# A change to a kernel

A Trainium2 kernel in raw Bass for eight cores. Each change is traced through the code before it is run; then its result is given, and at the end why.

## The inputs

From the reference program:

~~~python
kernel_name = 'mk_adaln_d1_jaxref_2048_6e315a'
~~~

The reference program's inputs, by name, type and shape, before any split over the cores:

~~~text
L0_attn_x: float32 [8, 2048, 2048]
L0_attn_Wq: float32 [2048, 2048]
L0_attn_Wk: float32 [2048, 2048]
L0_attn_Wv: float32 [2048, 2048]
L0_attn_Wo: float32 [2048, 2048]
L0_ffn_router_weight: float32 [8, 2048]
L0_ffn_gate_up_proj: float32 [8, 2816, 2048]
L0_ffn_down_proj: float32 [8, 2048, 1408]
L0_ffn_sh_gate_w: float32 [5632, 2048]
L0_ffn_sh_up_w: float32 [5632, 2048]
L0_ffn_sh_down_w: float32 [2048, 5632]
L0_ffn_shared_gate_w: float32 [1, 2048]
L0_c: float32 [8, 2048]
L0_wmod: float32 [2048, 12288]
~~~

## The kernel

This version passes the check below. Parts that the changes do not touch are left out, as marked.

~~~python
import contextlib
import numpy as np
import concourse.bass as bass
import concourse.mybir as mybir
from concourse.bass_utils import run_bass_kernel_spmd
F32 = mybir.dt.float32
F16 = mybir.dt.float16
I32 = mybir.dt.int32
I8 = mybir.dt.int8
AF = mybir.ActivationFunctionType
ALU = mybir.AluOpType
AX = mybir.AxisListType.X
KC = 16
S = 2048
D = 2048
# ... lines 16 to 22 left out
RING_ATT = 5
RING_FFN = 7
# ... lines 25 to 33 left out
MODC = {0: "sa", 1: "ca", 2: "ga", 3: "sb", 4: "cb", 5: "gb"}
MODF = (1, 2, 4, 5, 7, 8, 10, 11)
COLOF = {"sa": 0, "ca": 16, "sb": 32, "cb": 48}
SEMS = (
    "cons_in", "c_in", "cf_in", "smask_in", "rtsg_in", "siluc_ok", "silucb_ok",
    "group_done", "w_used", "mrow_ok", "modcol_ok", "gate_ok",
    "ln_stat", "ln_aggr", "rs_ok", "ln_rec", "xn_ok", "t1_ok", "hsc_ok",
    "k_ok", "kv_ok", "scan_ok", "vhat_ok", "wog_ok", "x1_ok", "t2_ok",
    "route", "sig_ok", "e2_ok", "gidx_ok",
    "sil_ok", "hid_ok", "ts_ok", "ssil_ok", "shid_ok", "y_ok", "yd_ok", "dw_in",
    "r_ok", "rsum_ok", "gated_ok", "base_ok", "ftmp_ok", "fin_ok", "eps_ok",
    "vv_ok", "mod_used",
)
def gate_or_up(q, n):
    return ("G", q, n // 2, "gu"[n % 2], (0, 1, 2, 3))
def program():
# ... lines 50 to 65 stand in the diff
    for t in range(4):
        p += [("WO", t, (0, 1))]
    for t in range(4):
        p += [("WO", t, (2, 3)), ("LN", 16 + t)]
    for t in range(4, 16):
        if t % 2 == 0:
            p += [("T2", t // 2 - 2)]
        p += [("WO", t, (0, 1, 2, 3)), ("LN", 16 + t)]
    p += [("T2", 6)]
    p += [("FFN",)]
    order = [0, 12, 1, 8, 2, 13, 3, 9, 4, 14, 5, 10, 6, 11, 7]
    first = order[0]
# ... lines 78 to 106 left out
    for q in range(NQ - 1):
        if q:
            shared += [gate_or_up(q, n) for n in range(2 * IM)]
        shared += [("D", q, pn, part) for pn in range(4) for part in range(4)]
# ... lines 111 to 117 left out
    p += [("D", 3, pn, part) for pn in range(4) for part in range(4)]
# ... lines 119 to 123 left out
    for st in prog:
# ... lines 125 to 142 left out
def cover(steps):
    out = list(steps)
    for st in steps:
        if st[0] == "SG" and st[2] == 0:
            i = out.index(st)
# ... lines 148 to 154 left out
def spread(a, cost, b, time):
    suma, sumb = sum(map(cost, a)), sum(map(time, b))
    out, ia, done, at = [], 0, 0.0, 0.0
    for x in b:
        while ia < len(a) and done * sumb <= at * suma:
            done += cost(a[ia])
# ... lines 161 to 167 left out
class Plan:
    def __init__(self, prog):
        self.g, self.freed, self.load, self.used, self.source = {}, [], {}, [], []
        self.place, self.turn, self.before = [], [], []
        self.last_in, self.ring, self.next = {}, RING_ATT, 0
        self.count = {}
        self.y = {}
        self.sd_order = []
        self.wused = 0
        self.slotno, self.tileno = {}, {}
        for st in prog:
            kind = st[0]
            if kind == "MOD":
# ... lines 181 to 189 stand in the diff
                        self.weights(("mod", fs, kk), ("WMOD", fs, kk), "group_done", self.last)
            elif kind == "COL":
                self.group(("col", st[1]), "modcol_ok")
            elif kind == "T1":
                for b in range(4):
                    self.group(("t1", st[1], b), "t1_ok")
            elif kind == "QKV":
                f, c = st[1:]
                for w, sem in (("k", "k_ok"), ("v", "kv_ok"), ("q", "vhat_ok")):
                    self.group((w, f, c), sem)
                    if c == 0:
                        self.weights((w, f), ("QKV", f, "kvq".index(w)), "group_done", 0)
                    if c == 3:
                        self.used[self.load[w, f]] = ("group_done", self.last)
            elif kind == "WO":
                for pn in st[2]:
                    self.group(("wo", st[1], pn), "x1_ok")
            elif kind == "T2":
                for b in range(4):
                    self.group(("t2", st[1], b), "t2_ok", 4)
            elif kind == "RT":
                self.group("rt", "route")
# ... lines 212 to 217 left out
            elif kind == "TK":
                self.group("tk", "gidx_ok")
            elif kind == "G":
                q, i, w, cs = st[1:]
                for c in cs:
                    self.group((w, q, i, c), "sil_ok" if w == "g" else "hid_ok")
# ... lines 224 to 228 left out
            elif kind == "TS":
# ... lines 230 to 233 left out
                for b in range(2):
                    self.group(("ts", s, t, b), "ts_ok", 8)
            elif kind == "SG":
                s, i = st[1:]
                for w, sem in (("sg", "ssil_ok"), ("su", "shid_ok")):
                    self.group((w, s, i), sem)
                    self.weights((w, s, i), ("GU", s, 2 * i + (w == "su")), "group_done", self.last)
            elif kind == "SD":
                s, pn = st[1:]
                for t in range(SIZES[s]):
                    self.y["sd", s, pn, t] = len(self.y)
                    self.group(("sd", s, pn, t), "y_ok")
                for kg in range(3):
                    self.weights(("sd", s, pn, kg), ("DN", s, pn, kg), "group_done", self.last)
            elif kind == "D":
                q, pn, part = st[1:]
                for t in range(4 * part, 4 * part + 4):
                    if q < 3:
                        self.y["d", q, pn, t] = len(self.y)
                    self.group(("d", q, pn, t), ("y_ok", "yd_ok", "yd_ok", "ftmp_ok")[q])
    def group(self, key, sem, by=1):
        self.count[sem] = self.count.get(sem, 0) + by
        self.g[key] = len(self.freed)
        self.freed.append((sem, self.count[sem]))
        self.last = len(self.freed)
# ... lines 259 to 278 left out
def _build():
# ... lines 280 to 286 left out
    def dram(name, shape, dtype, kind="ExternalInput"):
        return nc.dram_tensor(name, shape, dtype, kind=kind).ap()
    X = dram("X", [S, D], F32)
# ... lines 290 to 311 left out
    rb = [sbuf("rb0", [128, 32768], I8), sbuf("rb1", [128, 32768], I8)]
    s1 = sbuf("s1", [128, 4096], I8)
    wring = sbuf("wring", [128, RING_FFN * 4096], I8)
    late = wring[:, RING_ATT * 4096:RING_FFN * 4096]
    gab = sbuf("gab", [128, 4096], I8)
    gb16 = sbuf("gb16", [128, 2048], F16)
    def carve(region, off, dtype, *shape):
        n = int(np.prod(shape)) * (2 if dtype == F16 else 4)
        ap = region[:, off:off + n].bitcast(dtype)
        if len(shape) == 2:
            ap = ap.rearrange("p (a b) -> p a b", b=shape[-1])
# ... lines 323 to 330 stand in the diff
    kst = [carve(ra, 100352 + 1024 * i, F16, 512) for i in range(2)]
    kv = [carve(late, 2048 * i, F32, 512) for i in range(2)]
    kvt = [carve(late, 4096 + 2048 * i, F32, 512) for i in range(2)]
    mring = [carve(ra, 65536 + 4096 * i, F16, 2, 1024) for i in range(8)]
    vh = [carve(rb[i], 0, F16, KC, 1024) for i in range(2)]
    wo_t = [carve(ra, 65536, F16, KC, 512), carve(ra, 81920, F16, KC, 512),
            carve(ra, 0, F16, KC, 512), carve(ra, 16384, F16, KC, 512)]
    x1t = [carve(ra, 32768 + 8192 * i, F32, 2048) for i in range(4)]
    xn2 = [carve(late, 0, F16, 2048), carve(late, 4096, F16, 2048),
           carve(ra, 98304, F16, 2048), carve(s1, 0, F16, 2048)]
    ga16 = carve(gab, 0, F16, 2048)
    h2 = vh
    hid = carve(ra, 0, F16, IM, 2048)
    xg = carve(ra, 45056, F16, KC, 512)
# ... lines 345 to 394 left out
    ident, ones1, tri = cons[:, 0:128], cons[:, 128:256], cons[:, 256:384]
# ... lines 396 to 400 left out
    modv = sbuf("modv", [128, 64], F32)
    stats = sbuf("stats", [128, 24], F32)
    mv = sbuf("mv", [128, 2], F32)
    rs = sbuf("rs", [128, 1], F32)
    rr = sbuf("rr", [128, 1], F32)
    eps = sbuf("eps", [128, 1], F32)
    ps = [stack.enter_context(nc.psum_tensor(f"ps{i}", [128, 512], F32)).ap()
          for i in range(NBANK)]
    sem = {n: stack.enter_context(nc.semaphore(n)) for n in SEMS}
    def sems(name, n):
        return [stack.enter_context(nc.semaphore(f"{name}{i}")) for i in range(n)]
# ... lines 412 to 418 stand in the diff
    stag_in = sems("stag_in", 2)
    yst_sent = sems("yst_sent", NYST)
    dr_in = sems("dr_in", 2)
    prev_in = sems("prev_in", NPREV)
    yg_in = sems("yg_in", 2)
    sht_in = sems("sht_in", 2)
    x1h_in = sems("x1h_in", 2)
    base_sent = sems("base_sent", 2)
    fb_in = sems("fb_in", NFB)
    fb_sent = sems("fb_sent", NFB)
    def bank(key):
        return ps[pl.g[key] % NBANK]
    def bank16(key):
        return bank(key).bitcast(F16)
    def done(key):
        return pl.g[key] + 1
# ... lines 435 to 441 left out
    LAST_QKV = done(("q", 15, 3))
    LAST_WO = done(("wo", 15, 3))
    LAST_SD = done(("sd", order[-1], 3, SIZES[order[-1]] - 1))
    LAST_TS = done(("ts", order[-1], SIZES[order[-1]] - 1, 1))
    N_Y = len(pl.y)
    def ysent(y):
        return yst_sent[y % NYST], 16 * (y // NYST + 1)
    def pe_program():
        pe = nc.tensor
        def wait_bank(key):
            g = pl.g[key]
            if g >= NBANK:
                name, value = pl.freed[g - NBANK]
                pe.wait_ge(sem[name], value)
        def wait_load(key):
# ... lines 457 to 472 stand in the diff
                    pe.wait_ge(mod_in[kk], 16 * (fs - 3))
                    w = mring[kk]
                for j in range(2):
                    k = 2 * kk + j
                    lhs = siluc[:, k:k + 1] if row else silucb[:, k, :]
                    ma = pe.matmul(a, lhs, w[:, j, 0:512], start=(k == 0), stop=(k == KC - 1))
# ... lines 479 to 492 stand in the diff
            for b in range(4):
                wait_bank(("t1", p, b))
                for kk in range(4):
                    for j in range(2):
# ... lines 497 to 511 stand in the diff
                m.then_inc(sem["group_done"], 1)
        def wo(t, pns):
            v, c0 = vtile(t)
            pe.wait_ge(sem["vhat_ok"], 64)
            for pn in pns:
                pe.wait_ge(wo_in[pn], 64)
                wait_bank(("wo", t, pn))
                for k in range(KC):
                    m = pe.matmul(bank(("wo", t, pn)), v[:, k, c0:c0 + 128], wo_t[pn][:, k, :],
                                  start=(k == 0), stop=(k == KC - 1))
                m.then_inc(sem["group_done"], 1)
        def t2(p):
            pe.wait_ge(sem["xn_ok"], 16 + 2 * p + 2)
            for b in range(4):
                wait_bank(("t2", p, b))
                for kk in range(4):
                    for j in range(2):
                        k = 4 * b + kk
                        m = pe.transpose(
                            bank16(("t2", p, b))[:, kk * 256 + j * 128:kk * 256 + (j + 1) * 128],
                            xn2[(2 * p + j) % 4][:, k * 128:(k + 1) * 128], ident)
                m.then_inc(sem["group_done"], 1)
        def router():
# ... lines 535 to 537 left out
            for t in range(NT):
                v, c0 = vtile(t)
                for k in range(KC):
                    m = pe.matmul(bank("rt")[:, t * 16:t * 16 + 9], v[:, k, c0:c0 + 128],
                                  rtsg[:, k * 9:(k + 1) * 9], start=(k == 0),
                                  stop=(k == KC - 1))
            m.then_inc(sem["group_done"], 1)
        def prefix():
# ... lines 546 to 548 left out
            pe.matmul(bank("pfx")[:, 0:128], tri, flat, start=True, stop=True)
            pe.matmul(bank("pfx")[:, 128:256], ones1, flat, start=True,
                      stop=True).then_inc(sem["group_done"], 1)
        def tokens():
            wait_bank("tk")
            pe.wait_ge(sem["route"], R_TOK)
            for j in range(2 * NT):
                m = pe.matmul(bank("tk")[:, 0:NROWT], ohl[:, j, :], ohh[:, j, :],
                              start=(j == 0), stop=(j == 2 * NT - 1))
            m.then_inc(sem["group_done"], 1)
        def gate_up(q, i, w, cs):
            n = wait_load((w, q, i))
            for c in cs:
# ... lines 562 to 565 left out
                for k in range(KC):
                    m = pe.matmul(bank((w, q, i, c)), slot3(n, KC, 128)[:, k, :],
                                  v[:, k, (c % 2) * 512:(c % 2 + 1) * 512],
                                  start=(k == 0), stop=(k == KC - 1))
                m.then_inc(sem["group_done"], 1)
        def slot_tr(s, t):
            m = pl.tileno[s, t]
            pe.wait_ge(stag_in[m % 2], 16 * (m // 2 + 1))
            for b in range(2):
                wait_bank(("ts", s, t, b))
                for kk in range(8):
                    k = 8 * b + kk
                    x = pe.transpose(bank16(("ts", s, t, b))[:, kk * 128:(kk + 1) * 128],
                                     stag[m % 2][:, k * 128:(k + 1) * 128], ident)
                x.then_inc(sem["group_done"], 1)
        def slot_gate_up(s, i):
            wd = SIZES[s] * 128
            pe.wait_ge(sem["ts_ok"], KC * (pl.tileno[s, SIZES[s] - 1] + 1))
            for w in ("sg", "su"):
                n = wait_load((w, s, i))
                wait_bank((w, s, i))
                for k in range(KC):
                    m = pe.matmul(bank((w, s, i))[:, 0:wd], slot3(n, KC, 128)[:, k, :],
                                  xg[:, k, 0:wd], start=(k == 0), stop=(k == KC - 1))
                m.then_inc(sem["group_done"], 1)
        def slot_down(s, pn):
            pe.wait_ge(sem["shid_ok"], IM * (pl.slotno[s] + 1))
            n = [wait_load(("sd", s, pn, kg)) for kg in range(3)]
            for t in range(SIZES[s]):
                wait_bank(("sd", s, pn, t))
                for k in range(IM):
                    m = pe.matmul(bank(("sd", s, pn, t)), hids[:, k, t * 128:(t + 1) * 128],
                                  slot(n[k // 4])[:, (k % 4) * 512:(k % 4 + 1) * 512],
                                  start=(k == 0), stop=(k == IM - 1))
                m.then_inc(sem["group_done"], 1)
        def shared_down(q, pn, part):
            pe.wait_ge(sem["hid_ok"], 4 * IM * (q + 1))
            if (q, pn) in RING_PANELS:
                w = dr[pn - 1]
                pe.wait_ge(dr_in[pn - 1], 48)
            else:
                w = dw
                pe.wait_ge(sem["dw_in"], 48 * (4 * q + pn + 1 - (2 if (q, pn) == (3, 3) else 0)))
            for t in range(4 * part, 4 * part + 4):
                wait_bank(("d", q, pn, t))
                for k in range(IM):
                    m = pe.matmul(bank(("d", q, pn, t)), hid[:, k, t * 128:(t + 1) * 128],
                                  w[:, k, :], start=(k == 0), stop=(k == IM - 1))
                m.then_inc(sem["group_done"], 1)
        mrow_no = {}
        for st in prog:
            if st[0] == "MOD" and MODC[st[1] // 2] in COLOF:
                mrow_no[st[1]] = 2 * (len(mrow_no) + 1)
        pe.wait_ge(sem["cons_in"], 16)
        pe.wait_ge(sem["siluc_ok"], 1)
        for st in prog:
            kind, a = st[0], st[1:]
            if kind == "MOD":
                mod(*a)
            elif kind == "COL":
                col(*a)
            elif kind == "T1":
                t1(*a)
            elif kind == "QKV":
                qkv(*a)
            elif kind == "WO":
# ... lines 632 to 642 left out
            elif kind == "TS":
                slot_tr(*a)
            elif kind == "SG":
                slot_gate_up(*a)
            elif kind == "SD":
                slot_down(*a)
            elif kind == "D":
                shared_down(*a)
    def act_program():
        act = nc.scalar
        nrow = [0]
# ... lines 654 to 661 stand in the diff
            nrow[0] += 1
            for h in range(2):
# ... lines 664 to 669 stand in the diff
                act.copy(h1[:, 4 * b:4 * b + 4, p * 256:(p + 1) * 256],
                         bank16(("t1", p, b)).rearrange("p (k c) -> p k c", c=256)).then_inc(
                             sem["t1_ok"], 1)
        def qkv(f, c):
            n = f * 4 + c
            act.wait_ge(sem["group_done"], done(("k", f, c)))
            if n >= 2:
                act.wait_ge(sem["kv_ok"], n - 1)
            act.copy(kst[n % 2], bank(("k", f, c))).then_inc(sem["k_ok"], 1)
        def t2(p):
            v, c0 = vh[p // 4], (p % 4) * 256
            act.wait_ge(sem["modcol_ok"], 8)
            for k in range(KC):
                b = k // 4
                if k % 4 == 0:
                    act.wait_ge(sem["group_done"], done(("t2", p, b)))
                act.activation(v[:, k, c0:c0 + 256],
                               bank16(("t2", p, b))[:, (k % 4) * 256:(k % 4 + 1) * 256],
                               AF.Identity,
                               bias=modv[:, COLOF["sb"] + k:COLOF["sb"] + k + 1],
                               scale=modv[:, COLOF["cb"] + k:COLOF["cb"] + k + 1]).then_inc(
# ... lines 691 to 696 left out
        def gate(q, i, cs):
            for c in cs:
                n = (q * IM + i) * 4 + c
                act.wait_ge(sem["group_done"], done(("g", q, i, c)))
                if n >= 4:
                    act.wait_ge(sem["hid_ok"], n - 3)
                act.activation(sgt[c], bank(("g", q, i, c)), AF.Silu).then_inc(sem["sil_ok"], 1)
        def slot_gate_up(s, i):
            n = pl.slotno[s] * IM + i
            wd = SIZES[s] * 128
            act.wait_ge(sem["group_done"], done(("sg", s, i)))
            if n >= 2:
                act.wait_ge(sem["shid_ok"], n - 1)
            act.activation(ssgt[n % 2][:, 0:wd], bank(("sg", s, i))[:, 0:wd],
# ... lines 711 to 714 left out
        def slot_down(s, pn):
            for t in range(SIZES[s]):
                y = pl.y["sd", s, pn, t]
                act.wait_ge(sem["group_done"], done(("sd", s, pn, t)))
                wait_yst(y)
                act.copy(yst[y % NYST], bank(("sd", s, pn, t))).then_inc(sem["y_ok"], 1)
        def shared_down(pn, part):
            for t in range(4 * part, 4 * part + 4):
                y = pl.y["d", 0, pn, t]
                act.wait_ge(sem["group_done"], done(("d", 0, pn, t)))
                wait_yst(y)
                act.activation(yst[y % NYST], bank(("d", 0, pn, t)), AF.Copy,
                               scale=sig[:, t:t + 1]).then_inc(sem["y_ok"], 1)
        act.wait_ge(sem["c_in"], 16)
        act.activation(siluc, craw, AF.Silu).then_inc(sem["siluc_ok"], 1)
        act.wait_ge(sem["eps_ok"], 1)
        for st in prog:
            kind, a = st[0], st[1:]
# ... lines 733 to 739 stand in the diff
                qkv(*a)
            elif kind == "T2":
                t2(*a)
            elif kind == "R" and a[0] == "top":
                top()
            elif kind == "G" and a[2] == "g":
                gate(a[0], a[1], a[3])
            elif kind == "SG":
                slot_gate_up(*a)
            elif kind == "SD":
                slot_down(*a)
            elif kind == "D" and a[0] == 0:
                shared_down(a[1], a[2])
    def dve_program():
        dve = nc.vector
        rn = [0]
# ... lines 756 to 764 stand in the diff
                dve.wait_ge(sem["ln_aggr"], t)
            for j in range(4):
                m = dve.bn_stats(stats[:, 6 * j:6 * j + 6], src[:, 512 * j:512 * (j + 1)])
            m.then_inc(sem["ln_stat"], 1)
            dve.wait_ge(sem["ln_stat"], t + 1)
            if t:
                dve.wait_ge(sem["xn_ok"], t)
            dve.bn_aggr(mv, stats).then_inc(sem["ln_aggr"], 1)
            dve.wait_ge(sem["rs_ok"], t + 1)
# ... lines 774 to 782 stand in the diff
                    dve.wait_ge(sem["group_done"], done(("t2", n // 2 - 2, 3)))
                    dve.wait_ge(h2n_sent[n % 4], 16 * (n // 4))
            dve.tensor_scalar(dst, src, mv[:, 0:1], rr, op0=ALU.subtract,
                              op1=ALU.mult).then_inc(sem["xn_ok"], 1)
        def mod(fs):
            if MODC[fs // 2] in COLOF:
                return
            dst = ga16 if MODC[fs // 2] == "ga" else gb16
            for h in range(2):
                o = (fs % 2) * 1024 + h * 512
                g = dst[:, o:o + 512]
                b = bank(("mod", fs, h))
                dve.wait_ge(sem["group_done"], done(("mod", fs, h)))
                dve.tensor_scalar(g, b, 0.0, 2.0, op0=ALU.is_ge, op1=ALU.mult).then_inc(
                    sem["gate_ok"], 1)
                dve.wait_ge(sem["gate_ok"], gates[0] + 1)
                dve.scalar_tensor_tensor(b, g, -1.0, b, op0=ALU.add, op1=ALU.mult).then_inc(
                    sem["gate_ok"], 1)
                dve.wait_ge(sem["gate_ok"], gates[0] + 2)
                dve.tensor_single_scalar(b, b, 0.25, ALU.max).then_inc(sem["gate_ok"], 1)
                dve.wait_ge(sem["gate_ok"], gates[0] + 3)
# ... lines 804 to 822 stand in the diff
            n = f * 4 + c
            dve.wait_ge(sem["k_ok"], n + 1)
            dve.wait_ge(sem["group_done"], done(("v", f, c)))
            if n >= 2:
                dve.wait_ge(sem["scan_ok"], n - 1)
            dve.tensor_mul(kv[n % 2], kst[n % 2], bank(("v", f, c))).then_inc(sem["kv_ok"], 1)
            dve.wait_ge(sem["kv_ok"], n + 1)
            if n >= 2:
                dve.wait_ge(sem["vhat_ok"], n - 1)
            if n:
                dve.wait_ge(sem["scan_ok"], n)
            start = kvt[(n - 1) % 2][:, 511:512] if c else 0.0
            dve.tensor_tensor_scan(kvt[n % 2], kv[n % 2],
                                   ones1[:, 0:1].broadcast_to([128, 512]), start,
                                   op0=ALU.add, op1=ALU.mult).then_inc(sem["scan_ok"], 1)
            dve.wait_ge(sem["scan_ok"], n + 1)
            dve.wait_ge(sem["group_done"], done(("q", f, c)))
            dve.scalar_tensor_tensor(vh[c // 2][:, f, (c % 2) * 512:(c % 2 + 1) * 512],
                                     bank(("q", f, c)), DENOM, kvt[n % 2], op0=ALU.mult,
                                     op1=ALU.mult).then_inc(sem["vhat_ok"], 1)
        def wo(t, pns):
            for pn in pns:
                cols = slice(pn * 512, (pn + 1) * 512)
                b = bank(("wo", t, pn))
                dve.wait_ge(sem["gate_ok"], 16)
                dve.wait_ge(sem["group_done"], done(("wo", t, pn)))
# ... lines 849 to 852 left out
                dve.tensor_tensor(x1t[t % 4][:, cols], b, x1t[t % 4][:, cols],
                                  op=ALU.add).then_inc(sem["x1_ok"], 1)
# ... lines 855 to 863 left out
        def top():
            lr = lgt[:, :, 0:8]
            m1, m2, mx, dd, e2, tmp = v16
            dve.wait_ge(sem["group_done"], done("rt"))
            dve.wait_ge(sem["group_done"], done(("t2", 7, 3)))
            for i in range(4):
                dve.wait_ge(h2n_sent[i], 64)
            seq(dve.tensor_copy(lgt, bank("rt")[:, 0:256].rearrange(
# ... lines 872 to 877 left out
            seq(dve.scalar_tensor_tensor(rL2, rM1, -1e30, lr, op0=ALU.mult, op1=ALU.add))
# ... lines 879 to 884 left out
            seq(dve.tensor_tensor(rMh, rM1, rM2, op=ALU.add))
            dve.wait_ge(sem["e2_ok"], 1)
            seq(dve.tensor_single_scalar(tmp, e2, 1.0, ALU.add))
            seq(dve.reciprocal(w1, tmp))
            seq(dve.tensor_mul(w2, e2, w1))
        def rank():
            dve.wait_ge(sem["group_done"], done("pfx"))
            b = bank("pfx")
# ... lines 893 to 895 left out
            seq(dve.tensor_tensor_scan(rP.rearrange("p a b -> p (a b)"), smask,
                                       rT.rearrange("p a b -> p (a b)"), 0.0,
                                       op0=ALU.mult, op1=ALU.add))
# ... lines 899 to 901 left out
            seq(dve.tensor_tensor(rC, b[:, 0:128].rearrange("p (t e) -> p t e", e=8), rC,
                                  op=ALU.add))
            seq(dve.tensor_copy(rpos, rC))
            seq(dve.tensor_single_scalar(v8i, n8, 127.0, ALU.add))
# ... lines 906 to 911 left out
        def greedy(s):
# ... lines 913 to 920 left out
            seq(dve.scalar_tensor_tensor(mx, v1[1], -1000.0, mx, op0=ALU.mult, op1=ALU.add))
            seq(dve.scalar_tensor_tensor(dl, vv, base, oh, op0=ALU.add, op1=ALU.mult))
            seq(dve.tensor_tensor(rG, rC, wide8(taken), op=ALU.is_ge))
            seq(dve.tensor_mul(rG, rG, wide8(dl)))
            seq(dve.tensor_tensor(rpos, rpos, rG, op=ALU.add))
            seq(dve.scalar_tensor_tensor(taken, oh, z, taken, op0=ALU.mult, op1=ALU.add))
            seq(dve.scalar_tensor_tensor(rem, oh, -z, rem, op0=ALU.mult, op1=ALU.add))
            dve.scalar_tensor_tensor(oh, oh, z, dl, op0=ALU.mult, op1=ALU.add).then_inc(
# ... lines 929 to 933 left out
        def pos():
# ... lines 935 to 957 left out
            seq(dve.tensor_scalar(exs, exs, -1.0, 8.0, op0=ALU.mult, op1=ALU.add))
            def ids(dst, n, base):
                e = exs.unsqueeze(2).broadcast_to([128, NSL, n])
                b = base.unsqueeze(1).broadcast_to([128, NSL, n])
                seq(dve.scalar_tensor_tensor(dst, e, 128.0 * n, b, op0=ALU.mult, op1=ALU.add))
# ... lines 963 to 965 left out
        def slot_tokens():
            dve.wait_ge(sem["group_done"], done("tk"))
            dve.tensor_copy(gidx, bank("tk")[:, 0:NROWT]).then_inc(sem["gidx_ok"], 1)
        def gated_up(q, i, cs):
            if q == 0 and i == 8:
                for j in range(4):
                    dve.wait_ge(x1_sent[j], 64)
            for c in cs:
                n = (q * IM + i) * 4 + c
                dve.wait_ge(sem["sil_ok"], n + 1)
                dve.wait_ge(sem["group_done"], done(("u", q, i, c)))
# ... lines 977 to 982 stand in the diff
                dve.tensor_scalar(xg[:, k, t * 128:(t + 1) * 128],
                                  bank16(("ts", s, t, k // 8))[:, (k % 8) * 128:(k % 8 + 1) * 128],
                                  modv[:, COLOF["cb"] + k:COLOF["cb"] + k + 1],
                                  modv[:, COLOF["sb"] + k:COLOF["sb"] + k + 1],
                                  op0=ALU.mult, op1=ALU.add).then_inc(sem["ts_ok"], 1)
        def slot_gate_up(s, i):
            n = pl.slotno[s] * IM + i
            wd = SIZES[s] * 128
            dve.wait_ge(sem["ssil_ok"], n + 1)
            dve.wait_ge(sem["group_done"], done(("su", s, i)))
            dve.tensor_mul(hids[:, i, 0:wd], ssgt[n % 2][:, 0:wd],
                           bank(("su", s, i))[:, 0:wd]).then_inc(sem["shid_ok"], 1)
        def shared_more(q, pn, part):
            for t in range(4 * part, 4 * part + 4):
                y = pl.y["d", q, pn, t]
                n = ((q - 1) * 4 + pn) * NT + t
                dve.wait_ge(sem["group_done"], done(("d", q, pn, t)))
                dve.wait_ge(prev_in[n % NPREV], 16 * (n // NPREV + 1))
                dve.wait_ge(*ysent(y - NYST))
                dve.scalar_tensor_tensor(yst[y % NYST], bank(("d", q, pn, t)), sig[:, t:t + 1],
                                         prev[n % NPREV], op0=ALU.mult, op1=ALU.add).then_inc(
                                             sem["yd_ok"], 1)
        def base(t):
# ... lines 1006 to 1009 left out
            dve.scalar_tensor_tensor(yb[t % 2], yb[t % 2], w2[:, t:t + 1], ya[t % 2],
                                     op0=ALU.mult, op1=ALU.add).then_inc(sem["r_ok"], 1)
            dve.wait_ge(sem["r_ok"], 2 * t + 2)
            dve.wait_ge(sht_in[t % 2], 16 * (t // 2 + 1))
            dve.tensor_tensor(sht[t % 2], sht[t % 2], yb[t % 2], op=ALU.add).then_inc(
                sem["rsum_ok"], 1)
            dve.wait_ge(sem["rsum_ok"], t + 1)
            for h in range(2):
# ... lines 1018 to 1025 left out
                dve.tensor_tensor(x1h[n % 2], x1h[n % 2], gated, op=ALU.add).then_inc(
                    sem["base_ok"], 1)
        def finish(pn, part):
            if pn == 0 and part == 0:
                for i in range(2):
                    dve.wait_ge(base_sent[i], 16 * NT)
            for t in range(4 * part, 4 * part + 4):
# ... lines 1033 to 1035 left out
                dve.wait_ge(sem["group_done"], done(("d", 3, pn, t)))
                dve.scalar_tensor_tensor(ftmp[e % 2], bank(("d", 3, pn, t)), sig[:, t:t + 1],
# ... lines 1038 to 1040 left out
                dve.wait_ge(sem["ftmp_ok"], e + 1)
                dve.tensor_tensor(fbuf[e % NFB], ftmp[e % 2], fbuf[e % NFB],
                                  op=ALU.add).then_inc(sem["fin_ok"], 1)
        x1_no = {}
        dve.memset(eps, EPS).then_inc(sem["eps_ok"], 1)
        dve.wait_ge(sem["siluc_ok"], 1)
        dve.tensor_copy(silucb, siluc.unsqueeze(2).broadcast_to([128, KC, 128])).then_inc(
            sem["silucb_ok"], 1)
        dve.wait_ge(sem["cons_in"], 16)
        dve.wait_ge(sem["cf_in"], 16)
        for st in prog:
            kind, a = st[0], st[1:]
# ... lines 1053 to 1063 stand in the diff
                wo(*a)
            elif kind == "R":
                {"top": top, "rank": rank, "slot": greedy, "pos": pos}[a[0]](*a[1:])
            elif kind == "G" and a[2] == "u":
                gated_up(a[0], a[1], a[3])
            elif kind == "TK":
                slot_tokens()
            elif kind == "TS":
                slot_tr(*a)
            elif kind == "SG":
                slot_gate_up(*a)
            elif kind == "B":
# ... lines 1076 to 1080 left out
    def pool_program():
# ... lines 1082 to 1084 left out
        def load(key):
# ... lines 1086 to 1089 left out
            elif pl.place[n] == RING_ATT:
                gp.wait_ge(sem["group_done"], done(("t2", 7, 3)))
# ... lines 1092 to 1094 left out
            src = pl.source[n]
            what = src[0]
            dst = slot(n)
            into = slot_in[pl.place[n]]
            if what == "WMOD":
                gp.dma_start(dst, WMOD[src[1], src[2]]).then_inc(into, 16)
            elif what == "QKV":
                gp.dma_start(dst, WQKV[src[1], src[2]]).then_inc(into, 16)
            elif what == "SHGU":
                gp.dma_start(dst, SHGU[src[1]]).then_inc(into, 16)
            elif what == "GU":
                s, j = src[1:]
                gp.indirect_dma_start(dst, None, GUP, column(idg[:, s, j:j + 1]),
# ... lines 1108 to 1110 left out
            elif src[3] < 2:
                s, pn, kg = src[1:]
                gp.indirect_dma_start(dst, None, DWA,
# ... lines 1114 to 1116 left out
            else:
                s, pn, kg = src[1:]
                gp.indirect_dma_start(dst[:, 0:1536], None, DWB,
# ... lines 1120 to 1122 left out
        def mod_load(fs, kk):
            if fs > 4 and kk < 7:
                gp.wait_ge(sem["mod_used"], 7 * (fs - 5) + kk + 1)
            elif fs > 4:
                gp.wait_ge(sem["group_done"], done(("mod", fs - 1, 1)))
            gp.dma_start(mring[kk], WMOD[fs, kk].rearrange(
                "p (j c) -> p j c", c=1024)).then_inc(mod_in[kk], 16)
        def wo_load(n):
            pn, kg = n // 4, n % 4
            if n == 0:
                gp.wait_ge(sem["group_done"], done(("mod", 11, 1)))
            if n == 8:
                gp.wait_ge(sem["group_done"], LAST_QKV)
            gp.dma_start(wo_t[pn][:, 4 * kg:4 * kg + 4, :],
                         WO[n].rearrange("p (k c) -> p k c", c=512)).then_inc(wo_in[pn], 16)
        def gather(s, t):
# ... lines 1139 to 1145 left out
            if m >= 2:
                gp.wait_ge(sem["group_done"], done(("ts", *tiles[m - 2], 1)))
            gp.indirect_dma_start(stag[m % 2], None, H2N, column(gidx[:, row:row + 1])).then_inc(
                stag_in[m % 2], 16)
        def down_load(q, pn):
            if (q, pn) in RING_PANELS:
                dst, into = dr[pn - 1], dr_in[pn - 1]
                gp.wait_ge(sem["group_done"], done(("u", 3, IM - 1, 3)))
            else:
                dst, into = dw, sem["dw_in"]
                if (q, pn) == (3, 3):
                    gp.wait_ge(sem["group_done"], done(("d", 3, 0, NT - 1)))
                elif q or pn:
                    gp.wait_ge(sem["group_done"], done(("d", q - (pn == 0), (pn - 1) % 4, NT - 1)))
            for k0, k1 in ((0, 4), (4, 8), (8, IM)):
                gp.dma_start(dst[:, k0:k1, :], SHD[q, pn][:, k0:k1, :]).then_inc(into, 16)
        def y_gather(t):
            if t == 0:
                gp.wait_ge(sem["group_done"], LAST_SD)
                for y in range(N_Y - NYST, N_Y):
                    gp.wait_ge(*ysent(y))
            if t >= 2:
                gp.wait_ge(sem["rsum_ok"], t - 1)
            gp.indirect_dma_start(ya[t % 2], None, Y, column(posi[:, 0, t:t + 1])).then_inc(
                yg_in[t % 2], 16)
            gp.indirect_dma_start(yb[t % 2], None, Y, column(posi[:, 1, t:t + 1])).then_inc(
                yg_in[t % 2], 16)
        tiles = [e for e, _ in sorted(pl.tileno.items(), key=lambda x: x[1])]
        gup_end = gp.to_reg(NE * 22 * 128 - 1)
        dwa_end = gp.to_reg(NE * 8 * 128 - 1)
        dwb_end = gp.to_reg(NE * 4 * 128 - 1)
# ... lines 1177 to 1183 stand in the diff
                        mod_load(a[0], kk)
            elif kind == "QKV":
                if a[1] == 0:
                    for w in "kvq":
                        load((w, a[0]))
            elif kind == "WOLD":
                wo_load(*a)
            elif kind == "G":
                if 0 in a[3]:
                    load((a[2], a[0], a[1]))
            elif kind == "GA":
                gather(*a)
            elif kind == "SG":
                load(("sg", *a))
                load(("su", *a))
            elif kind == "SD":
                for kg in range(3):
                    load(("sd", *a, kg))
            elif kind == "DL":
                down_load(*a)
            elif kind == "B":
                y_gather(*a)
# ... lines 1206 to 1214 stand in the diff
                sp.wait_ge(sem["xn_ok"], 16 + t - 3)
            sp.dma_start(x1t[t % 4], X[t * 128:(t + 1) * 128, :]).then_inc(xr_in[t % 4], 16)
        def ln2_out(t):
            sp.wait_ge(sem["x1_ok"], 8 + 2 * (t + 1) if t < 4 else 16 + 4 * (t - 3))
            sp.dma_start(X1[t * 128:(t + 1) * 128, :], x1t[t % 4]).then_inc(x1_sent[t % 4], 16)
            sp.wait_ge(sem["xn_ok"], 16 + t + 1)
            sp.dma_start(H2N[t * 128:(t + 1) * 128, :], xn2[t % 4]).then_inc(h2n_sent[t % 4], 16)
            if t + 4 < 16:
                x_again(t + 4)
        ny = {"y_ok": 0, "yd_ok": 0}
        def y_store(y, dst, name):
            ny[name] += 1
            sp.wait_ge(sem[name], ny[name])
            sp.dma_start(dst, yst[y % NYST]).then_inc(yst_sent[y % NYST], 16)
        def prev_load(q, pn, t):
            n = ((q - 1) * 4 + pn) * NT + t
            if n == 0:
                sp.wait_ge(sem["t2_ok"], 128)
                sp.wait_ge(h2n_sent[3], 64)
            if n >= NPREV:
                sp.wait_ge(sem["yd_ok"], n - NPREV + 1)
            sp.wait_ge(*ysent(pl.y["d", q - 1, pn, t]))
            sp.dma_start(prev[n % NPREV],
                         SH[t * 128:(t + 1) * 128, pn * 512:(pn + 1) * 512]).then_inc(
                             prev_in[n % NPREV], 16)
        def x1_half(n):
            t, h = n // 2, n % 2
            if n >= 2:
                sp.wait_ge(base_sent[n % 2], 16 * (n // 2))
            sp.dma_start(x1h[n % 2], X1[t * 128:(t + 1) * 128,
                                        h * 1024:(h + 1) * 1024]).then_inc(x1h_in[n % 2], 16)
        def sh_load(t):
            if t >= 2:
                sp.wait_ge(sem["gated_ok"], 2 * t - 2)
            sp.dma_start(sht[t % 2], SH[t * 128:(t + 1) * 128, :]).then_inc(sht_in[t % 2], 16)
        def base(t):
            if t == 0:
                sp.wait_ge(sem["group_done"], LAST_SD)
                for y in range(N_Y - NYST, N_Y):
                    sp.wait_ge(*ysent(y))
# ... lines 1255 to 1259 left out
            for n in (2 * t, 2 * t + 1):
                h = n % 2
                sp.wait_ge(sem["base_ok"], n + 1)
                sp.dma_start(X1[t * 128:(t + 1) * 128, h * 1024:(h + 1) * 1024],
# ... lines 1264 to 1267 left out
        def f_load(e):
            t, pn = fin[e]
            if e == 0:
                for i in range(2):
                    sp.wait_ge(base_sent[i], 16 * NT)
            if e >= NFB:
                sp.wait_ge(fb_sent[e % NFB], 16 * (e // NFB))
            sp.dma_start(fbuf[e % NFB],
                         X1[t * 128:(t + 1) * 128, pn * 512:(pn + 1) * 512]).then_inc(
                             fb_in[e % NFB], 16)
        def f_store(e):
            t, pn = fin[e]
            sp.wait_ge(sem["fin_ok"], e + 1)
            sp.dma_start(OUT[t * 128:(t + 1) * 128, pn * 512:(pn + 1) * 512],
                         fbuf[e % NFB]).then_inc(fb_sent[e % NFB], 16)
        sp.dma_start(craw, CC).then_inc(sem["c_in"], 16)
        sp.dma_start(cons, CONSTS).then_inc(sem["cons_in"], 16)
        sp.dma_start(cf, CF).then_inc(sem["cf_in"], 16)
        for t in range(16):
            x_load(t)
        sp.wait_ge(sem["group_done"], LAST_QKV)
        for t in range(4):
            x_again(t)
        for st in prog:
# ... lines 1292 to 1294 left out
            elif kind == "RT":
                sp.wait_ge(sem["group_done"], done(("t2", 7, 3)))
                sp.dma_start(smask, SMASK).then_inc(sem["smask_in"], 16)
                sp.dma_start(iota, IOTA).then_inc(sem["smask_in"], 16)
# ... lines 1299 to 1304 left out
            elif kind == "D" and a[0] < 3:
                q, pn, part = a
                tiles = range(4 * part, 4 * part + 4)
# ... lines 1308 to 1323 left out
        for i in range(NFB):
            sp.wait_ge(fb_sent[i], 16 * len(range(i, len(fin), NFB)))
# ... lines 1326 to 1337 left out
def _prep_inputs(ins):
# ... lines 1339 to 1384 left out
    for b in range(8):
        m = dict(shared)
        m["X"] = np.ascontiguousarray(x[b])
# ... lines 1388 to 1396 left out
~~~

## The check

Each version is built for the chip and then run in the instruction-level simulator with its race detector on. The run must end, and the outputs must be finite and agree with the reference within bounds. A version can fail by a data race, a semaphore race, a deadlock, NaN or inf, wrong values, a read of memory that it has not written, or a refusal by the build. The simulator fills memory that was never written with NaN and refuses most reads of bytes that still belong to an earlier tile.

## Change 1, to the kernel above

~~~diff
--- before.py
+++ after.py
@@ -50,16 +50,18 @@
     p = []
     for q in range(8):
         p += [("LN", 2 * q), ("LN", 2 * q + 1), ("T1", q)]
+        p += [("MOD", q // 2, q % 2 * 4, q % 2 * 4 + 4)]
         if q % 2 == 1:
-            p += [("MOD", q // 2), ("COL", q // 2)]
-    p += [("HSC",)]
-    for f in range(16):
+            p += [("COL", q // 2)]
+    p += [("HSC", 0), ("HSC", 1), ("QKV", 0, 0), ("HSC", 2), ("QKV", 0, 1), ("HSC", 3),
+          ("QKV", 0, 2), ("QKV", 0, 3)]
+    for f in range(1, 16):
         for c in range(4):
             p += [("QKV", f, c)]
             if c == 0 and f - 1 in MODF and MODC[(4 + MODF.index(f - 1)) // 2] in COLOF:
                 p += [("COL", 4 + MODF.index(f - 1))]
         if f in MODF:
-            p += [("MOD", 4 + MODF.index(f))]
+            p += [("MOD", 4 + MODF.index(f), 0, 8)]
         if f >= 12:
             p += [("WOLD", 2 * (f - 12)), ("WOLD", 2 * (f - 12) + 1)]
     p += [("WOLD", n) for n in range(8, 16)]
@@ -181,9 +183,10 @@
                 fs = st[1]
                 sem = "mrow_ok" if MODC[fs // 2] in COLOF else "gate_ok"
                 by = 1 if sem == "mrow_ok" else 4
-                self.group(("mod", fs, 0), sem, by)
-                self.group(("mod", fs, 1), sem, by)
-                for kk in range(8 if fs < 4 else 0):
+                if st[3] == 8:
+                    self.group(("mod", fs, 0), sem, by)
+                    self.group(("mod", fs, 1), sem, by)
+                for kk in range(*st[2:]) if fs < 4 else ():
                     if kk < 7:
                         self.weights(("mod", fs, kk), ("WMOD", fs, kk), *self.use())
                     else:
@@ -323,8 +326,9 @@
         if len(shape) == 3:
             ap = ap.rearrange("p (a b c) -> p a b c", b=shape[1], c=shape[2])
         return ap
-    xt = [carve(rb[0], 8192 * i, F32, 2048) for i in range(4)]
-    xn = [carve(late, 4096 * i, F16, 2048) for i in range(2)]
+    xt = ([carve(rb[0], 8192 * i, F32, 2048) for i in range(4)]
+          + [carve(rb[1], 8192 * i, F32, 2048) for i in range(2)])
+    xn = [carve(rb[1], 16384 + 4096 * i, F16, 2048) for i in range(4)]
     silucb = carve(s1, 0, F16, KC, 128)
     mrow = carve(ra, 98304, F16, 1024)
     h1 = carve(ra, 0, F16, KC, 2048)
@@ -412,7 +416,7 @@
     mod_in = sems("mod_in", 8)
     slot_in = sems("slot_in", RING_FFN)
     wo_in = sems("wo_in", 4)
-    xt_in = sems("xt_in", 4)
+    xt_in = sems("xt_in", 6)
     xr_in = sems("xr_in", 4)
     x1_sent = sems("x1_sent", 4)
     h2n_sent = sems("h2n_sent", 4)
@@ -457,16 +461,17 @@
             n = pl.load[key]
             pe.wait_ge(slot_in[pl.place[n]], 16 * pl.turn[n])
             return n
-        def mod(fs):
+        def mod(fs, kk0, kk1):
             row = MODC[fs // 2] in COLOF
             a, b = bank(("mod", fs, 0)), bank(("mod", fs, 1))
             if row:
                 a, b = a[0:1, :], b[0:1, :]
             else:
                 pe.wait_ge(sem["silucb_ok"], 1)
-            wait_bank(("mod", fs, 0))
-            wait_bank(("mod", fs, 1))
-            for kk in range(8):
+            if kk0 == 0:
+                wait_bank(("mod", fs, 0))
+                wait_bank(("mod", fs, 1))
+            for kk in range(kk0, kk1):
                 if fs < 4:
                     w = slot3(wait_load(("mod", fs, kk)), 2, 1024)
                 else:
@@ -479,14 +484,19 @@
                     mb = pe.matmul(b, lhs, w[:, j, 512:1024], start=(k == 0), stop=(k == KC - 1))
                 if kk < 7:
                     mb.then_inc(sem["w_used" if fs < 4 else "mod_used"], 1)
-            ma.then_inc(sem["group_done"], 1)
-            mb.then_inc(sem["group_done"], 1)
+            if kk1 == 8:
+                ma.then_inc(sem["group_done"], 1)
+                mb.then_inc(sem["group_done"], 1)
         def col(fs):
             wait_bank(("col", fs))
             pe.wait_ge(sem["mrow_ok"], mrow_no[fs])
             for j in range(8):
+                one = MODC[fs // 2] in ("ca", "cb")
                 m = pe.matmul(bank(("col", fs))[:, j:j + 1], mrow[0:1, j * 128:(j + 1) * 128],
-                              ones1[0:1, 0:1], start=True, stop=True)
+                              ones1[0:1, 0:1], start=True, stop=not one)
+                if one:
+                    m = pe.matmul(bank(("col", fs))[:, j:j + 1], ones1[0:1, :],
+                                  ones1[0:1, 0:1], start=False, stop=True)
             m.then_inc(sem["group_done"], 1)
         def t1(p):
             pe.wait_ge(sem["xn_ok"], 2 * p + 2)
@@ -497,15 +507,15 @@
                         k = 4 * b + kk
                         m = pe.transpose(
                             bank16(("t1", p, b))[:, kk * 256 + j * 128:kk * 256 + (j + 1) * 128],
-                            xn[j][:, k * 128:(k + 1) * 128], ident)
+                            xn[(2 * p + j) % 4][:, k * 128:(k + 1) * 128], ident)
                 m.then_inc(sem["group_done"], 1)
         def qkv(f, c):
             for w in "kvq":
                 n = wait_load((w, f))
                 wait_bank((w, f, c))
                 for k in range(KC):
-                    if f == 0 and c == 0 and w == "k":
-                        pe.wait_ge(sem["hsc_ok"], k + 1)
+                    if f == 0 and w == "k":
+                        pe.wait_ge(sem["hsc_ok"], KC * c + k + 1)
                     m = pe.matmul(bank((w, f, c)), slot3(n, KC, 128)[:, k, :],
                                   h1[:, k, c * 512:(c + 1) * 512],
                                   start=(k == 0), stop=(k == KC - 1))
@@ -654,8 +664,8 @@
         def ln(t):
             act.wait_ge(sem["ln_aggr"], t + 1)
             act.activation(rs, mv[:, 1:2], AF.Sqrt, bias=eps).then_inc(sem["rs_ok"], 1)
-        def mod(fs):
-            if MODC[fs // 2] not in COLOF:
+        def mod(fs, kk1):
+            if MODC[fs // 2] not in COLOF or kk1 < 8:
                 return
             if nrow[0]:
                 act.wait_ge(sem["modcol_ok"], nrow[0])
@@ -664,6 +674,11 @@
                 act.wait_ge(sem["group_done"], done(("mod", fs, h)))
                 act.copy(mrow[0:1, h * 512:(h + 1) * 512],
                          bank(("mod", fs, h))[0:1, :]).then_inc(sem["mrow_ok"], 1)
+        def col(fs):
+            c0 = COLOF[MODC[fs // 2]] + 8 * (fs % 2)
+            act.wait_ge(sem["group_done"], done(("col", fs)))
+            act.copy(modv[:, c0:c0 + 8], bank(("col", fs))[:, 0:8]).then_inc(
+                sem["modcol_ok"], 1)
         def t1(p):
             for b in range(4):
                 act.wait_ge(sem["group_done"], done(("t1", p, b)))
@@ -733,7 +748,9 @@
             if kind == "LN":
                 ln(*a)
             elif kind == "MOD":
-                mod(*a)
+                mod(a[0], a[2])
+            elif kind == "COL":
+                col(*a)
             elif kind == "T1":
                 t1(*a)
             elif kind == "QKV":
@@ -756,9 +773,9 @@
         gates = [0]
         nh = [0]
         def ln(t):
-            src, n = (xt[t % 4], t) if t < 16 else (x1t[t % 4], t - 16)
+            src, n = (xt[t % 6], t) if t < 16 else (x1t[t % 4], t - 16)
             if t < 16:
-                dve.wait_ge(xt_in[t % 4], 16 * (t // 4 + 1))
+                dve.wait_ge(xt_in[t % 6], 16 * (t // 6 + 1))
             else:
                 dve.wait_ge(sem["x1_ok"], x1_no[n])
             if t:
@@ -774,9 +791,9 @@
             dve.reciprocal(rr, rs).then_inc(sem["ln_rec"], 1)
             dve.wait_ge(sem["ln_rec"], t + 1)
             if t < 16:
-                dst = xn[t % 2]
-                if t >= 2:
-                    dve.wait_ge(sem["group_done"], done(("t1", t // 2 - 1, 3)))
+                dst = xn[t % 4]
+                if t >= 4:
+                    dve.wait_ge(sem["group_done"], done(("t1", t // 2 - 2, 3)))
             else:
                 dst = xn2[n % 4]
                 if n >= 4:
@@ -804,19 +821,12 @@
                 dve.scalar_tensor_tensor(g, g, -1.0, b, op0=ALU.add, op1=ALU.mult).then_inc(
                     sem["gate_ok"], 1)
                 gates[0] += 4
-        def col(fs):
-            v = MODC[fs // 2]
-            c0 = COLOF[v] + 8 * (fs % 2)
-            dve.wait_ge(sem["group_done"], done(("col", fs)))
-            dve.tensor_single_scalar(modv[:, c0:c0 + 8], bank(("col", fs))[:, 0:8],
-                                     1.0 if v in ("ca", "cb") else 0.0, ALU.add).then_inc(
-                                         sem["modcol_ok"], 1)
-        def hscale():
-            dve.wait_ge(sem["t1_ok"], 32)
+        def hscale(c):
+            dve.wait_ge(sem["t1_ok"], 8 * (c + 1))
             dve.wait_ge(sem["modcol_ok"], 4)
             for k in range(KC):
-                dve.tensor_scalar(h1[:, k, :], h1[:, k, :],
-                                  modv[:, COLOF["ca"] + k:COLOF["ca"] + k + 1],
+                part = h1[:, k, c * 512:(c + 1) * 512]
+                dve.tensor_scalar(part, part, modv[:, COLOF["ca"] + k:COLOF["ca"] + k + 1],
                                   modv[:, COLOF["sa"] + k:COLOF["sa"] + k + 1],
                                   op0=ALU.mult, op1=ALU.add).then_inc(sem["hsc_ok"], 1)
         def qkv(f, c):
@@ -977,6 +987,7 @@
                 dve.tensor_mul(hid[:, i, c * 512:(c + 1) * 512], sgt[c],
                                bank(("u", q, i, c))).then_inc(sem["hid_ok"], 1)
         def slot_tr(s, t):
+            dve.wait_ge(sem["modcol_ok"], 8)
             for k in range(KC):
                 if k % 8 == 0:
                     dve.wait_ge(sem["group_done"], done(("ts", s, t, k // 8)))
@@ -1053,11 +1064,9 @@
             if kind == "LN":
                 ln(*a)
             elif kind == "MOD":
-                mod(*a)
-            elif kind == "COL":
-                col(*a)
+                mod(a[0])
             elif kind == "HSC":
-                hscale()
+                hscale(*a)
             elif kind == "QKV":
                 qkv(*a)
             elif kind == "WO":
@@ -1177,7 +1186,7 @@
         for st in prog:
             kind, a = st[0], st[1:]
             if kind == "MOD":
-                for kk in range(8):
+                for kk in range(a[1], a[2]):
                     if a[0] < 4:
                         load(("mod", a[0], kk))
                     else:
@@ -1206,9 +1215,9 @@
     def sp_program():
         sp = nc.sync
         def x_load(t):
-            if t >= 4:
-                sp.wait_ge(sem["xn_ok"], t - 3)
-            sp.dma_start(xt[t % 4], X[t * 128:(t + 1) * 128, :]).then_inc(xt_in[t % 4], 16)
+            if t >= 6:
+                sp.wait_ge(sem["xn_ok"], t - 5)
+            sp.dma_start(xt[t % 6], X[t * 128:(t + 1) * 128, :]).then_inc(xt_in[t % 6], 16)
         def x_again(t):
             if t >= 4:
                 sp.wait_ge(x1_sent[t % 4], 16 * (t // 4))
~~~

### Trace

1. The diff, hunk by hunk.
   - Step list: `MOD` for fs 0..3 splits into two halves ("MOD", fs, 0, 4) and ("MOD", fs, 4, 8), each behind a T1. `HSC` splits into four and is interleaved with QKV 0. Later MODs carry 0, 8.
   - Plan: the two mod groups are numbered only when st[3] == 8, and weights cover range(*st[2:]).
   - Buffers: xt becomes 6 slots (rb[0] and rb[1]), xn becomes 4 slots in rb[1] in place of `late`.
   - xt_in: 6 semaphores.
   - PE mod: partial k ranges, bank waits only at kk0 == 0, group_done only at kk1 == 8.
   - PE col: a second accumulating matmul adds 1 for ca, cb. PE t1 reads xn[(2p+j)%4]. PE qkv waits hsc_ok per chunk.
   - ACT: mod returns for kk1 < 8. A new col copies into modv and increments modcol_ok.
   - DVE: ln slot indices, col removed, hscale per 512 columns, slot_tr waits modcol_ok 8.
   - Pool loops kk over a[1]..a[2]. SP x_load works modulo 6.

2. Space and aliasing. rb[1] has 32768 bytes per partition: xt[4], xt[5] take 0..16384, xn takes 16384 + 4·4096 = 32768. That fits exactly. xn is F16 2048, so 4096 bytes each. vh[1] shares rb[1] and is first written in qkv(0, 2), after the wait for the q group of chunk 2; PE issues that group after all T1 transposes, and the hscale waits cover t1_ok. No overlap in time remains.

3. xt and xn reuse. x_load(6) waits xn_ok ≥ 1, the end of the last read of tile 0; x_load(15) waits 10, tile 9, and slot 15%6 = 3 = 9%6. ln(6) waits xt_in[0] ≥ 32, the second load of the slot. ln(4) waits done(t1, 0, 3), and xn[0] was read by t1(0). ln(15) waits done of t1 5, which read tiles 10 and 11; slot 15%4 = 3 = 11%4. Closed by these waits.

4. PSUM banks of the split mod. Are banks 0 and 1 overwritten while the mod is half done? NBANK is in lines left out; PSUM has eight banks, taken as 8 here. Groups: t1(0) = 0..3, t1(1) = 4..7, mod(0) = 8, 9, col = 10. Mod writes banks 0, 1 after waiting on freed[0], freed[1] (t1_ok 1, 2), and t1(1) in between writes banks 4..7. For fs = 1: t1(2) = 11..14, t1(3) = 15..18, mod = 19, 20 on banks 3, 4, while t1(3) uses 7, 0, 1, 2. For fs = 3: mod = 41, 42 on banks 1, 2, and t1(7) = 37..40 uses 5, 6, 7, 0. No bank is shared. group_done is incremented in numbering order, because the mod increments come after t1 of the odd q.

5. Ring loads. Plan and Pool walk the same steps, so weights kk 0..3 and then 4..7 get the same order in both. kk = 7 is freed by group_done self.last, taken after both mod groups are numbered. That matches `mb.then_inc(sem["group_done"], 1)`.

6. Now the count in `col`: `pe.wait_ge(sem["mrow_ok"], mrow_no[fs])`. The table is built by lines the diff does not touch: `if st[0] == "MOD" and MODC[st[1] // 2] in COLOF: mrow_no[st[1]] = 2 * (len(mrow_no) + 1)`. Does it survive two MOD steps per fs? Before the change each fs came once: 2, 4, 6, 8.
   After it, prog holds ("MOD", 0, 0, 4): len is 0, so mrow_no[0] = 2. Then ("MOD", 0, 4, 8): the right side is evaluated with len 1, so mrow_no[0] = 4.
   fs 1: first 2·(1+1) = 4, then 2·(2+1) = 6. fs 2 ends at 8, fs 3 at 10. For fs 6 the key appears once with len 4, giving 10; fs 9 gives 16.

7. Who increments mrow_ok? Only the ACT copy in mod, once per h, so two per fs, and the half with kk1 < 8 returns without an increment. After MOD 0 completes, mrow_ok is 2.
   PE then meets ("COL", 0), which stands right behind the second half, and waits for mrow_ok ≥ 4. The next two increments come from ACT mod(1), which waits `done(("mod", 1, 0))`: a group PE would finish only after COL 0, since its queue is in program order.
   ACT itself reaches its new col(0) and waits group_done ≥ 11, the increment of PE's col(0). PE waits for ACT and ACT for PE. Nothing else raises mrow_ok.

8. Could another fault come first? Up to that point the run has LN 0..3, T1 0 and 1, and MOD 0. DVE stalls in ln(4), because its sqrt on ACT stands behind col(0); SP may have loaded up to tile 9, covered by step 3. Writes to h1 (ra 0..65536) and mrow (ra 98304) are disjoint. No race or unwritten read arises there.

9. Remaining places, briefly.
   - col's added matmul: ones1[0:1, :] is a one-row stationary operand of 128 columns, the same contraction and output shape as the first. start=False adds onto the column just written, whose bit the preceding start set, as the Trainium skill's PSUM page states. Legal and correct in value.
   - hscale(c) waits t1_ok 8(c+1), two T1 pairs of four increments each, which is 512 columns. qkv(0, c) waits hsc_ok 16c + k + 1. These counts agree.
   - ACT col reads PSUM and writes SBUF, allowed for that engine.
   - slot_tr's wait of 8 equals the eight COLs.

10. Forecast: the buffers, banks and chunk counts hold, but the unchanged `mrow_no` loop counts a split MOD twice, so PE's first COL waits for 4 when only 2 can arrive. It holds on every schedule and is met early, so the run should stop in a deadlock.

Verdict before the run: it deadlocks (chance of passing: 3 in 100).

### Result

The version deadlocked.

~~~text
DeadlockException: Deadlock detected!
simulate(): machine quiescent with 5 timeline(s) still parked — deadlock:
  Core 0: PE waits for ACT, ACT waits for PE.
  Core 0: PE is stuck at I-154 (EventSemaphore, just before kernel.py:495): mrow_ok (Sem109) is 2 and must be >= 4. ACT I-24805 (TensorCopy, kernel.py:675) would add 1, but comes 28 instructions after I-24777, where ACT is stuck; 13 more instructions would add to it.
  Core 0: ACT is stuck at I-24777 (EventSemaphore, just before kernel.py:680): group_done (Sem107) is 10 and must be >= 11. PE I-162 (Matmult, kernel.py:495) would add 1, but comes 8 instructions after I-154, where PE is stuck; 1540 more instructions would add to it.
  Core 0: PL is stuck at I-32272 (EventSemaphore, just before kernel.py:1109): w_used (Sem108) is 7 and must be >= 8. PE I-206 (Matmult, kernel.py:484) would add 1, but comes 52 instructions after I-154, where PE is stuck; 20 more instructions would add to it.
  Core 0: DVE is stuck at I-27077 (EventSemaphore, just before kernel.py:791): rs_ok (Sem114) is 4 and must be >= 5. ACT I-24780 (Activation, kernel.py:666) would add 1, but comes 3 instructions after I-24777, where ACT is stuck; 27 more instructions would add to it.
  Core 0: SP is stuck at I-34042 (EventSemaphore, just before kernel.py:1220): xn_ok (Sem116) is 4 and must be >= 5. DVE I-27081 (TensorScalarPtr, kernel.py:802) would add 1, but comes 4 instructions after I-27077, where DVE is stuck; 27 more instructions would add to it.
~~~

## Trying a fix

Steps 6 and 7 found this fault: the message has PE parked with `mrow_ok` at 2 needing 4, and ACT with `group_done` at 10 needing 11. The `mrow_no` loop must count only the half ending at 8, the one for which ACT increments.

~~~diff
--- before.py
+++ after.py
@@ -625,5 +625,5 @@
         mrow_no = {}
         for st in prog:
-            if st[0] == "MOD" and MODC[st[1] // 2] in COLOF:
+            if st[0] == "MOD" and st[3] == 8 and MODC[st[1] // 2] in COLOF:
                 mrow_no[st[1]] = 2 * (len(mrow_no) + 1)
         pe.wait_ge(sem["cons_in"], 16)
~~~

With only completed halves counted, the table reads 2, 4, 6, 8 for fs 0 to 3 and 10 to 16 for fs 6 to 9, exactly what ACT supplies before each COL. The patch moves no buffer. The remaining risk is a fault of change 1 hidden behind the early stop, in the reused `rb[1]`, the interleaved HSC steps or left-out lines; the printed waits and bank numbers there agree, so passing is likely. Chance of passing: 90 in 100.

The patched version passed the check.

The pass confirms that this edit removes the deadlock and that the rest of change 1 gets through the check; the patched version was not run on a chip. It cures the fault: PE's `col` waits for a count that ACT's copies reach. Nothing is given up, and no wait is added. The printed code shows no other loop with this slip. The other hunks passed together; no run tested one of them alone.

## Why change 1 failed

A wait needs a count that can arrive before it, so a table of wait values has to count only the steps that produce increments. The rule comes from the code. Before the change each fs stood once in the program, so the same `mrow_no` lines gave 2, 4, 6, 8 for fs 0 to 3. A chip would hang too (not run), since the debugging page of the Trainium skill names unsatisfiable semaphore waits as a cause of hangs.

The trace in hindsight. The forecast was right, by the right cause: steps 6 and 7 decided it, and they hold.

Step 4 took eight banks because the line for `NBANK` is left out, and the failing run does not test its figures past fs 0. The patched version, which differs from the failing one only in the table, settles the doubts of steps 3, 4 and 9 in the simulator: slot reuse, the half-done banks, the added matmul and the chunk counts.

To carry over. When one step of a program list is split into several, check every other loop over that list that counts steps, above all one using the length of a dictionary keyed by a value that now repeats, and recompute the waits it feeds.
